# A change to a kernel

A Trainium2 kernel in Tile. Each change is traced through the code before it is run; then its result is given, and at the end why.

## The inputs

From the reference program:

~~~python
kernel_name = 'mk_xattn_seq_d4_seqx_r4_b4bd35'
~~~

The reference program's inputs, by name, type and shape:

~~~text
x: float32 [4, 512, 512]
ctx_2048: float32 [4, 512, 512]
mask_Bx1xSxS2_ff0: float32 [4, 1, 512, 512]
mask_BxS2_ik0: int32 [4, 512]
L0_xattn_Wq: float32 [512, 512]
L0_xattn_bq: float32 [512]
L0_xattn_Wk: float32 [512, 128]
L0_xattn_bk: float32 [128]
L0_xattn_Wv: float32 [512, 128]
L0_xattn_bv: float32 [128]
L0_xattn_Wo: float32 [512, 512]
L0_xattn_bo: float32 [512]
L0_xattn_gamma: float32 [512]
L0_xattn_beta: float32 [512]
L1_xattn_ln1_w: float32 [512]
L1_xattn_ln1_b: float32 [512]
L1_xattn_ln2_w: float32 [512]
L1_xattn_ln2_b: float32 [512]
L1_xattn_maa_x: float32 [512]
L1_xattn_maa_w: float32 [512]
L1_xattn_maa_k: float32 [512]
L1_xattn_maa_v: float32 [512]
L1_xattn_maa_r: float32 [512]
L1_xattn_maa_g: float32 [512]
L1_xattn_maa_w1: float32 [512, 160]
L1_xattn_maa_w2: float32 [5, 32, 512]
L1_xattn_time_decay: float32 [512]
L1_xattn_decay_w1: float32 [512, 64]
L1_xattn_decay_w2: float32 [64, 512]
L1_xattn_faaaa: float32 [32, 16, 1]
L1_xattn_Wr: float32 [512, 512]
L1_xattn_Wk: float32 [512, 512]
L1_xattn_Wv: float32 [512, 512]
L1_xattn_Wg: float32 [512, 512]
L1_xattn_Wo: float32 [512, 512]
L1_xattn_gn_w: float32 [512]
L1_xattn_gn_b: float32 [512]
L1_xattn_fmaa_k: float32 [512]
L1_xattn_fmaa_r: float32 [512]
L1_xattn_fWk: float32 [512, 512]
L1_xattn_fWr: float32 [512, 512]
L1_xattn_fWv: float32 [512, 512]
L2_xattn_ln1_w: float32 [512]
L2_xattn_ln1_b: float32 [512]
L2_xattn_ln2_w: float32 [512]
L2_xattn_ln2_b: float32 [512]
L2_xattn_maa_x: float32 [512]
L2_xattn_maa_w1: float32 [512, 160]
L2_xattn_maa_w2: float32 [5, 32, 512]
L2_xattn_maa_stack: float32 [5, 512]
L2_xattn_time_decay: float32 [512]
L2_xattn_decay_w1: float32 [512, 64]
L2_xattn_decay_w2: float32 [64, 512]
L2_xattn_faaaa: float32 [32, 16]
L2_xattn_Wr: float32 [512, 512]
L2_xattn_Wk: float32 [512, 512]
L2_xattn_Wv: float32 [512, 512]
L2_xattn_Wg: float32 [512, 512]
L2_xattn_Wo: float32 [512, 512]
L2_xattn_gn_w: float32 [512]
L2_xattn_gn_b: float32 [512]
L2_xattn_ffn_maa_k: float32 [512]
L2_xattn_ffn_maa_r: float32 [512]
L2_xattn_ffn_Wk: float32 [512, 512]
L2_xattn_ffn_Wr: float32 [512, 512]
L2_xattn_ffn_Wv: float32 [512, 512]
L3_xattn_q_w: float32 [512, 512]
L3_xattn_q_b: float32 [512]
L3_xattn_kv_w: float32 [512, 1024]
L3_xattn_kv_b: float32 [1024]
L3_xattn_out_w: float32 [512, 512]
L3_xattn_out_b: float32 [512]
L3_xattn_postnorm_w: float32 [512]
L3_xattn_mlp_w1: float32 [512, 2048]
L3_xattn_mlp_b1: float32 [2048]
L3_xattn_mlp_w2: float32 [2048, 512]
L3_xattn_mlp_b2: float32 [512]
~~~

## The kernel

This version passes the check below. Parts that the changes do not touch are left out, as marked.

~~~python
from contextlib import ExitStack
import concourse.bass as bass
import concourse.tile as tile
from concourse import mybir
from concourse._compat import with_exitstack
from concourse.masks import make_identity
F32 = mybir.dt.float32
I32 = mybir.dt.int32
AF = mybir.ActivationFunctionType
ALU = mybir.AluOpType
AX = mybir.AxisListType
PSUM = bass.MemoryType.PSUM
P = 128
B, L, C = 4, 512, 512
KC = C // P
LT = L // P
HS = 16
TS = 256
BUFS = {"mix": 4, "cx": 3}
NW = 4
NVEC = 15
(V_MAAX, V_MAA, V_DECAY, V_LN1W, V_LN1B, V_GNW, V_GNB, V_LN2W, V_LN2B, V_FK, V_FR) = (
# ... lines 23 to 25 left out
def tile_xattn_rwkv_perceiver(ctx: ExitStack, tc: tile.TileContext, t: dict, out: bass.AP):
    nc = tc.nc
    const = ctx.enter_context(tc.tile_pool(name="const", bufs=1))
    xpool = ctx.enter_context(tc.tile_pool(name="xres", bufs=1))
    wpool = ctx.enter_context(tc.tile_pool(name="w", bufs=NW))
    ident = const.tile([P, P], F32, name="ident")
    make_identity(nc, ident)
    mhalf = const.tile([P, TS // 4], F32, name="mhalf")
    nc.gpsimd.memset(mhalf, -0.5)
    def group_mask(n, name):
        g = P // n
        m = const.tile([P, n], F32, name=name)
        nc.gpsimd.memset(m, 1.0)
        nc.gpsimd.affine_select(
            out=m, in_=m, compare_op=ALU.is_ge, fill=0.0, base=0, pattern=[[-g, n]], channel_multiplier=1
        )
        nc.gpsimd.affine_select(
            out=m, in_=m, compare_op=ALU.is_ge, fill=0.0, base=g - 1, pattern=[[g, n]], channel_multiplier=-1
        )
        return m
    mask16 = group_mask(8, "mask16")
    xn = [[xpool.tile([P, C], F32, name=f"x_{b}_{lt}") for lt in range(LT)] for b in range(B)]
    def load_w(src, name):
        w = wpool.tile([P, KC, C], F32, tag="w", name=name)
        nc.sync.dma_start(w, src.rearrange("(k p) n -> p k n", p=P))
        return w
    def row_bcast(pool, src, n, name):
        r = pool.tile([P, n], F32, name=name)
        nc.sync.dma_start(r, src[None, :].to_broadcast([P, n]))
        return r
    def mm(ps, pairs):
        for i, (lhsT, rhs) in enumerate(pairs):
            nc.tensor.matmul(ps, lhsT, rhs, start=(i == 0), stop=(i == len(pairs) - 1))
    def inv_sqrt(pool, var, n, scale, eps, tag):
        r = pool.tile([P, n], F32, tag=tag, name=tag)
        nc.vector.tensor_scalar(r, var, scale, eps, ALU.mult, ALU.add)
        nc.gpsimd.tensor_tensor(r, r, mhalf[:, :n], ALU.pow)
        return r
    def layer_norm(pool, tiles, eps, dst):
        n = len(tiles)
        mv = pool.tile([P, n, 2], F32, tag="ln_mv", name="ln_mv")
        for i, x in enumerate(tiles):
            st = pool.tile([P, 6], F32, tag="ln_st", name="ln_st", bufs=2)
            nc.vector.bn_stats(st, x)
            nc.vector.bn_aggr(mv[:, i, :], st)
        rstd = inv_sqrt(pool, mv[:, :, 1], n, 1.0, eps, "ln_rs")
        for i, x in enumerate(tiles):
            nc.vector.tensor_scalar(dst[i], x, mv[:, i, 0:1], rstd[:, i : i + 1], ALU.subtract, ALU.mult)
    psum = {}
    def psum_tile(shape, name):
        pool, tag = psum["p"]
        return pool.tile(shape, F32, tag=tag, name=name)
    def layer0(ahead, ep):
        NG, NKV, HD = 4, 8, 16
        NR = 4
        with (
            tc.tile_pool(name="l0c", bufs=1) as cp,
            tc.tile_pool(name="l0b", bufs=2) as bp,
            tc.tile_pool(name="l0s", bufs=2) as sp,
            tc.tile_pool(name="l0ps", bufs=7, space=PSUM) as ps_s,
            tc.tile_pool(name="l0po", bufs=1, space=PSUM) as ps_o,
        ):
            wk = cp.tile([P, KC, P], F32, name="wk")
            nc.sync.dma_start(wk, t["L0_Wk"].rearrange("(k p) n -> p k n", p=P))
            bk = cp.tile([P, 1], F32, name="bk")
            nc.sync.dma_start(bk, t["L0_bk"][:, None])
            bq = cp.tile([P, NG], F32, name="bq")
# ... lines 93 to 95 left out
            pm2 = cp.tile([P, 2], F32, name="pm2")
            nc.vector.tensor_reduce(pm2, par, AX.X, ALU.add)
            bkm = cp.tile([P, 2], F32, name="bkm")
            nc.vector.tensor_scalar(bkm, pm2, bk, None, ALU.mult)
            one2 = cp.tile([P, 2], F32, name="one2")
# ... lines 101 to 105 left out
            mxs = cp.tile([P, 2, LT, P], F32, name="mxs")
            nc.gpsimd.memset(mxs, 0.0)
            st = {}
            FIRST, PIECE, TURN, SUMS, LAST = range(5)
            def halves(ps, pairs):
                for i, (lhsT, rhs) in enumerate(pairs):
                    if i == len(pairs) // 2:
                        yield 1, PIECE
                    nc.tensor.matmul(ps, lhsT, rhs, start=(i == 0), stop=(i == len(pairs) - 1))
            def loads(b):
                nonlocal wq, wv, bv
                d = st[b] = {"q": [None] * NG, "nm": [None] * LT, "nmT": [None] * LT, "o2": None}
                cT = d["cT"] = wpool.tile([P, KC, L], F32, tag="w", name="cT")
# ... lines 119 to 122 left out
                xT = d["xT"] = wpool.tile([P, KC, L], F32, tag="w", name="xT")
                nc.sync.dma_start(xT, t["xT"][:, b * L : (b + 1) * L].rearrange("(k p) n -> p k n", p=P))
                if wv is None:
                    wv = cp.tile([P, KC, P], F32, name="wv")
# ... lines 127 to 129 left out
            def mask(b, lt):
                nm = st[b]["nm"][lt] = bp.tile([P, L], F32, tag="nm", name="nm", bufs=5)
                nc.sync.dma_start(nm, t["mask0"][b, 0, lt * P : (lt + 1) * P, :])
            def residual(b):
                nonlocal wo, bo, gamma, beta
                if wo is None:
                    wo = load_w(t["L0_Wo"], "l0_wo")
                    bo = row_bcast(cp, t["L0_bo"], C, "bo")
                    gamma = row_bcast(cp, t["L0_gamma"], C, "gamma")
                    beta = row_bcast(cp, t["L0_beta"], C, "beta")
                for lt in range(LT):
                    nc.sync.dma_start(xn[b][lt], t["x"][b, lt * P : (lt + 1) * P, :])
                st[b]["rows"] = bo, gamma, beta
            def rows_again(b):
                rows = wpool.tile([P, KC, C], F32, tag="w", name="rows")
                for i, n in enumerate(("bo", "gamma", "beta")):
                    nc.sync.dma_start(rows[:, i], t["L0_" + n][None, :].to_broadcast([P, C]))
                st[b]["rows"] = rows[:, 0], rows[:, 1], rows[:, 2]
                st[b]["o3"] = sp.tile([P, LT, KC, P], F32, tag="aT", name="o3s", bufs=5)
            def keys(b):
                d = st[b]
                km = d["km"] = bp.tile([P, 2, L], F32, tag="km", name="km")
                pk = ps_s.tile([P, L], F32, tag="s", name="pk")
                yield from halves(pk, [(wk[:, k, :], d["cT"][:, k, :]) for k in range(KC)])
                for a in range(2):
                    nc.scalar.activation(
                        km[:, a, :], pk, AF.Identity, bias=bkm[:, a : a + 1], scale=pm2[:, a : a + 1]
                    )
            def vals(b):
                d = st[b]
                vp = d["vp"] = bp.tile([P, LT, NKV, 2 * HD], F32, tag="vp", name="vp")
                nc.gpsimd.memset(vp, 0.0)
                nc.gpsimd.memset(vp[:, :, :, HD : HD + 1], 1.0)
                pv = ps_s.tile([P, LT, NKV, HD], F32, tag="s", name="pv")
                for s in range(LT):
# ... lines 165 to 174 left out
            def query(b, g):
                d = st[b]
                q = d["q"][g] = bp.tile([P, L], F32, tag="q", name="q", bufs=3)
                pq = ps_s.tile([P, L], F32, tag="s", name="pq")
                yield from halves(pq, [(wq[:, k, g * P : (g + 1) * P], d["xT"][:, k, :]) for k in range(KC)])
                nc.scalar.activation(q, pq, AF.Identity, bias=bq[:, g : g + 1], scale=0.25)
            def maskT(b, s):
                d = st[b]
                pt = ps_s.tile([P, L], F32, tag="s", name="ptm")
                for lt in range(LT):
                    nc.tensor.transpose(pt[:, lt * P : (lt + 1) * P], d["nm"][lt][:, s * P : (s + 1) * P], ident)
                nmT = d["nmT"][s] = bp.tile([P, L], F32, tag="nmT", name="nmT", bufs=5)
                nc.scalar.copy(nmT, pt)
            def scores(u):
# ... lines 189 to 191 left out
                for r in range(NR):
                    rs = slice(32 * r, 32 * r + 32)
                    psc = ps_s.tile([P, L], F32, tag="s", name="psc")
                    nc.tensor.matmul(
                        psc,
                        d["q"][g][rs, lt * P : (lt + 1) * P],
                        d["km"][rs, a, :],
                        start=True,
                        stop=True,
                        tile_position=(32 * r, 0),
                    )
                    ps.append(psc)
                for r in range(NR):
                    sc = sp.tile([P, L], F32, tag="sc", name="sc", bufs=1)
                    c = 32 * r + HD * (1 - a)
                    nc.vector.tensor_tensor_reduce(
                        sc, ps[r], d["nm"][lt], 1.0, -3.0e38, ALU.add, ALU.max, mxs[:, a, lt, c : c + 1]
                    )
            def lowered(u):
                b, g, a, _ = u
                d = st[b]
                pt = ps_s.tile([P, LT, P], F32, tag="s", name="pmx")
                for lt in range(LT):
                    nc.tensor.transpose(pt[:, lt, :], mxs[:, a, lt, :], ident)
                q2 = d["q2", a] = sp.tile([P, L], F32, tag="q2", name="q2")
                nc.vector.tensor_tensor(q2, d["q"][g], pt.rearrange("p l q -> p (l q)"), ALU.subtract)
            def turned(u, s, aT):
                b, g, a, _ = u
                d = st[b]
                w = sp.tile([P, NR, L], F32, tag="aT", name="aT", bufs=5)
                aT.append(w)
                nmT = d["nmT"][s]
                n = NR if u == units[-1] else 1
                for r in range(NR):
                    rs = slice(32 * r, 32 * r + 32)
                    pst = ps_s.tile([P, L], F32, tag="s", name="pst")
                    nc.tensor.matmul(
                        pst,
                        d["km"][rs, a, s * P : (s + 1) * P],
                        d["q2", a][rs, :],
                        start=True,
                        stop=True,
                        tile_position=(32 * r, 0),
                    )
                    if r < n:
                        nc.vector.tensor_tensor(w[:, r, :], pst, nmT, ALU.add)
                    else:
                        nc.scalar.copy(w[:, r, :], pst)
                if n < NR:
                    nc.gpsimd.tensor_tensor(
                        w[:, n:, :], w[:, n:, :], nmT[:, None, :].to_broadcast([P, NR - n, L]), ALU.add
                    )
            def weights(s, aT):
                w = aT[s].rearrange("p r l -> p (r l)")
                nc.scalar.activation(w, w, AF.Exp)
            def values(u, aT, po, s):
                b, g, a, _ = u
                for r in range(NR):
                    nc.tensor.matmul(
                        po[32 * r : 32 * r + 32, :],
                        st[b]["vp"][:, s, 2 * r + a, :],
                        aT[s][:, r, :],
                        start=(s == 0),
                        stop=(s == LT - 1),
                        tile_position=(0, 32 * r),
                    )
            def outputs(u, po):
                b, g, a, _ = u
                d = st[b]
                o1 = sp.tile([P, L], F32, tag="o1", name="o1")
                nc.scalar.copy(o1, po)
                yield 1, PIECE
                pn = ps_s.tile([P, LT, NR, 2 * HD], F32, tag="s", name="pn")
                for lt in range(LT):
                    nc.tensor.transpose(
                        pn[:, lt].rearrange("p r d -> p (r d)"), o1[:, lt * P : (lt + 1) * P], ident
                    )
                yield 0, LAST
                if d["o2"] is None:
                    d["o2"] = [
                        sp.tile([P, NR, 2, NG, HD], F32, tag="o2", name="o2", bufs=2 * LT) for _ in range(LT)
                    ]
                rs = sp.tile([P, LT, NR], F32, tag="rs", name="rs")
                nc.vector.reciprocal(rs, pn[:, :, :, HD])
                for lt in range(LT):
                    nc.vector.tensor_tensor(
                        d["o2"][lt][:, :, a, g, :],
                        pn[:, lt, :, :HD],
                        rs[:, lt, :, None].to_broadcast([P, NR, HD]),
                        ALU.mult,
                    )
            def finish(b, lt):
                x = xn[b][lt]
                bo, gamma, beta = st[b]["rows"]
                final = b + 1 == B
                nc.gpsimd.tensor_tensor(x, x, bo, ALU.add)
                o2 = st[b]["o2"][lt].rearrange("p r a g d -> p (r a g d)")
                pt = ps_s.tile([P, KC, P], F32, tag="s", name="pt2")
                for k in range(KC):
                    nc.tensor.transpose(pt[:, k, :], o2[:, k * P : (k + 1) * P], ident)
                y = st[b]["o3"][:, lt] if final else sp.tile([P, KC, P], F32, tag="o1", name="o3")
                nc.scalar.copy(y, pt)
                yield (1 + lt if final else 2), PIECE
                pp = ps_s.tile([P, C], F32, tag="s", name="pp")
                pairs = [(y[:, k, :], wo[:, k, :]) for k in range(KC)]
                if final:
                    mm(pp, pairs)
                else:
                    yield from halves(pp, pairs)
                yield 0, LAST
                nc.vector.tensor_tensor(x, pp, x, ALU.add)
                if not final:
                    yield 1, LAST
                mv = ep.tile([P, 2, 2], F32, tag="mv_mix", name="ln_mv")[:, 0]
                s6 = ep.tile([P, 6], F32, tag="ln_st", name="ln_st", bufs=4)
                nc.vector.bn_stats(s6, x)
                nc.vector.bn_aggr(mv, s6)
                rstd = inv_sqrt(ep, mv[:, 1:2], 1, 1.0, 1e-6, "rs_mix")
                yield 1, LAST
                nc.vector.tensor_scalar(x, x, mv[:, 0:1], rstd, ALU.subtract, ALU.mult)
                nc.gpsimd.tensor_tensor(x, x, gamma, ALU.mult)
                nc.gpsimd.tensor_tensor(x, x, beta, ALU.add)
            units = [(b, g, a, lt) for b in range(B) for g in range(NG) for a in range(2) for lt in range(LT)]
            NU = len(units) // B
            todo = {}
            def later(i, ph, f, *args):
                todo.setdefault((i, ph), []).append(lambda: f(*args))
            def spread(i, gen):
                at = next(gen, None)
                if at:
                    later(i + at[0], at[1], spread, i + at[0], gen)
            def piece(i, f, *args):
                later(i, PIECE, lambda: spread(i, f(*args)))
            def values_of(u, aT, s, box):
                if s == 0:
                    box.append(ps_o.tile([P, L], F32, tag="o", name="po"))
                values(u, aT, box[0], s)
            def outputs_of(i, u, box):
                spread(i, outputs(u, box[0]))
            for b in range(B):
                o = b * NU
                ld = loads(b)
                if b == 0:
                    for _ in ld:
                        pass
                    for lt in range(LT):
                        mask(b, lt)
                    for gen in (keys(b), query(b, 0)):
                        for _ in gen:
                            pass
                    piece(0, vals, b)
                    for s in range(LT):
                        later(1 + s, PIECE, maskT, b, s)
                else:
                    later(o - 29, LAST, next, ld)
                    later(o - 16, LAST, next, ld)
                    piece(o - 14, keys, b)
                    piece(o - 10, vals, b)
                    piece(o - 4, query, b, 0)
                    for s in range(LT):
                        later(o - 4 + s, LAST, mask, b, s)
                        later(o + 2 + s, PIECE, maskT, b, s)
                later(o + 2, LAST, residual, b)
                for g in range(1, NG):
                    piece(o + (2, 6, 14)[g - 1], query, b, g)
                for lt in range(LT):
                    n = o + NU + (10 + LT * lt if b + 1 < B else 11)
                    piece(n, finish, b, lt)
            later((B - 1) * NU + 27, LAST, rows_again, B - 1)
            psum["p"] = ps_s, "s"
            next(ahead)
            later(NU + 2, LAST, next, ahead)
            for n in range(6):
                later((B - 1) * NU + (17, 18, 19, 20, 22, 24)[n], PIECE if n in (2, 5) else LAST, next, ahead)
            for i in range(len(units) + 20):
                if i < len(units):
                    u = units[i]
                    scores(u)
                    if u[3] == LT - 1:
# ... lines 371 to 381 left out
    def recurrent(lp, ep):
        NI = 4
        NT = TS // P
        units = [(li, b, hf) for li in (1, 2) for b in range(B) for hf in range(L // TS)]
        orders = {1: "wkvrg", 2: "kwvrg"}
        G = 2 * NI
        TP = TS // 2
        EARLY, SOON, MID, LATE = range(4)
        mp = sp = pvr = pyp = W = A = None
        k32 = group_mask(32, "k32")
        ksel = lp.tile([P, 4, 32], F32, name="ksel")
        nc.vector.tensor_copy(ksel, k32[:, None, :].to_broadcast([P, 4, 32]))
        kself = ksel.rearrange("p a h -> p (a h)")
        g32 = lp.tile([P, 32], F32, name="g32")
        nc.vector.tensor_reduce(g32, ident.rearrange("p (a h) -> p h a", a=4), AX.X, ALU.add)
        gm32 = lp.tile([P, 32], F32, name="gm32")
        nc.vector.tensor_scalar(gm32, g32, 1.0 / HS, None, ALU.mult)
        vsel = lp.tile([P, 32, 4], F32, name="vsel")
        nc.vector.tensor_copy(vsel, g32[:, :, None].to_broadcast([P, 32, 4]))
        vself = vsel.rearrange("p h a -> p (h a)")
        gsel = lp.tile([P, 4, 32], F32, name="gsel")
        nc.vector.tensor_copy(gsel, g32[:, None, :].to_broadcast([P, 4, 32]))
        gself = gsel.rearrange("p a h -> p (a h)")
        gmean = lp.tile([P, P], F32, name="gmean")
        nc.vector.tensor_scalar(gmean, gself, 1.0 / HS, None, ALU.mult)
        rp = lp.tile([P, TS], F32, name="rp")
        nc.gpsimd.memset(rp, 0.0)
        stT = lp.tile([P, KC, B, 2], F32, name="stT")
        nc.sync.dma_start(stT, t["stT"].rearrange("(k p) b r -> p k b r", p=P))
        yield
        small = {}
        def load_small(li):
            n = f"L{li}_"
            d = small[li] = {}
            vec = d["vec"] = lp.tile([P, KC, NVEC], F32, tag="vec", name=n + "vec", bufs=2)
            nc.sync.dma_start(vec, t[n + "vec"].rearrange("(k p) v -> p k v", p=P))
            vk = d["vk"] = lp.tile([P, NI, NVEC], F32, tag="veck", name=n + "veck", bufs=2)
            nc.sync.dma_start(vk, t[n + "vec"].rearrange("(p i) v -> p i v", i=NI))
            u = d["u"] = lp.tile([P, NI], F32, tag="u", name=n + "u", bufs=2)
            nc.sync.dma_start(u, t[n + "u"].rearrange("h (a i) -> (h a) i", i=NI))
            vp = lp.tile([P, NI, NVEC], F32, tag="vecp", name=n + "vecp", bufs=1)
# ... lines 423 to 426 left out
            gn = d["gn"] = lp.tile([P, NI, 2], F32, tag="gnv", name=n + "gn", bufs=2)
            nc.vector.tensor_scalar(gn, vp[:, :, V_GNW : V_GNB + 1], 0.5, None, ALU.mult)
            w1 = d["w1"] = lp.tile([P, KC, 160], F32, tag="w1", name=n + "w1")
            nc.sync.dma_start(w1, t[n + "maa_w1"].rearrange("(k p) n -> p k n", p=P))
            w2 = d["w2"] = lp.tile([P, C], F32, tag="w2", name=n + "w2")
            nc.sync.dma_start(w2, t[n + "maa_w2"][0:4].rearrange("f d c -> (f d) c"))
            dw1 = d["dw1"] = lp.tile([P, KC, 64], F32, tag="dw1", name=n + "dw1")
            nc.sync.dma_start(dw1, t[n + "decay_w1"].rearrange("(k p) n -> p k n", p=P))
            dw2 = d["dw2"] = lp.tile([96, C], F32, tag="dw2", name=n + "dw2")
# ... lines 436 to 439 left out
        def perm(w, i):
            return w.rearrange("p (m i) -> p i m", i=NI)[:, i]
        def flat(a):
            return a.rearrange("p a l -> p (a l)")
        def pairs(a):
            return a.rearrange("p i (m o) -> p i o m", o=2)
        def firsts(a):
            return a[:, :, :TP]
        def seconds(a):
            return a[:, :, TP:]
        def stats(tag, tiles):
            mv = ep.tile([P, NT, 2], F32, tag="mv_" + tag, name="ln_mv")
            for i, x in enumerate(tiles):
                s6 = ep.tile([P, 6], F32, tag="ln_st", name="ln_st", bufs=4)
                nc.vector.bn_stats(s6, x)
                nc.vector.bn_aggr(mv[:, i, :], s6)
            nm = mv[:, :, 0]
            nc.vector.tensor_scalar(nm, nm, -1.0, None, ALU.mult)
            rstd = inv_sqrt(ep, mv[:, :, 1], NT, 1.0, 1e-5, "rs_" + tag)
            nc.gpsimd.tensor_tensor(nm, nm, rstd, ALU.mult)
            return nm, rstd
        def scaled(tag, tiles, nm, rstd):
            if mp:
                z = mp.tile([P, NT, C], F32, tag=tag, name="z", bufs=BUFS[tag])
            else:
                z = wpool.tile([P, 2, NT, C], F32, tag="w", name="z0")[:, 0]
            for i, x in enumerate(tiles):
                nc.scalar.activation(
                    z[:, i], x, AF.Identity, bias=nm[:, i : i + 1], scale=rstd[:, i : i + 1]
                )
            return z
        def turned(z, vec, xa, wi, bi):
            for k in range(0, KC, 2):
                pt = psum_tile([P, 2, NT, P], "ptn")
                for a in range(2):
                    for i in range(NT):
                        nc.tensor.transpose(pt[:, a, i, :], z[:, i, (k + a) * P : (k + a + 1) * P], ident)
                for a in range(2):
                    nc.scalar.activation(
                        xa[:, k + a],
                        pt[:, a].rearrange("p i l -> p (i l)"),
                        AF.Identity,
                        bias=vec[:, k + a, bi : bi + 1],
                        scale=vec[:, k + a, wi : wi + 1],
                    )
        def added(dst, src):
            nc.gpsimd.dma_start(dst, src, accum_op=ALU.add)
        def shift(sx, cur, before):
            nc.gpsimd.tensor_tensor(sx[:, :, 1:], cur[:, :, : TS - 1], cur[:, :, 1:], ALU.subtract)
            nc.gpsimd.tensor_tensor(sx[:, :, 0], before, cur[:, :, 0], ALU.subtract)
        st = {}
        def mixes(q):
            li, b, hf = units[q]
            n = f"L{li}_"
            if li not in small:
# ... lines 495 to 499 left out
            cur = lp.tile([P, KC, TS], F32, tag="xa", name="xa")
# ... lines 501 to 506 left out
            last = d["last"] = ep.tile([P, KC], F32, tag="last", name="last")
            nc.scalar.copy(last, cur[:, :, TS - 1])
            yield -11 if q == 1 else -9, MID
            if mp:
                sx = mp.tile([P, KC, TS], F32, tag="sx", name="sx", bufs=1)
            else:
                both = wpool.tile([P, 2, KC, TS], F32, tag="w", name="sx0")
# ... lines 514 to 516 left out
            if mp:
                mix = mp.tile([P, KC, TS], F32, tag="mix", name="mixx", bufs=BUFS["mix"])
# ... lines 519 to 523 left out
            th = lp.tile([P, 2, TS], F32, tag="th", name="th")
# ... lines 525 to 539 left out
            def second(pair):
                for x in pair:
                    ms[x] = mp.tile([P, KC, TS], F32, tag="mix", name="mix_" + x, bufs=BUFS["mix"])
                for k in range(0, KC, 2):
                    pms = {x: psum_tile([P, 2, TS], "pmm") for x in pair}
                    for a in range(2):
                        for x in pair:
                            f = order.index(x)
                            r, w = (32 * f, c["w2"]) if f < 4 else (64, c["dw2"])
                            nc.tensor.matmul(
                                pms[x][:, a, :],
                                w[r : r + 32, (k + a) * P : (k + a + 1) * P],
                                th[r : r + 32, f // 4, :],
                                start=True,
                                stop=True,
                                tile_position=(r, 0),
                            )
# ... lines 557 to 562 left out
            def mixed(pair):
                for x in pair:
                    nc.vector.tensor_tensor(ms[x], ms[x], sx, ALU.mult)
                    if q:
                        added(ms[x], cur)
                    else:
                        nc.vector.tensor_tensor(ms[x], ms[x], cur, ALU.add)
            def product(x):
                dst = d[x] = mp.tile(full, F32, tag="o_" + x, name="o_" + x, bufs=1 if x == "v" else 2)
# ... lines 572 to 604 left out
            def gated():
                for dst, pm in gates:
                    nc.vector.scalar_tensor_tensor(dst, dst, 1.0, pm, ALU.add, ALU.mult)
# ... lines 608 to 614 left out
            if hf == 0:
                S = d["S"] = sp.tile([P, NI, HS], F32, tag="S", name="S")
# ... lines 617 to 622 left out
            td = sp.tile([64, TS], F32, tag="td", name="td", bufs=1)
# ... lines 624 to 626 left out
            w = d["w"] = mp.tile(full, F32, tag="o_w", name="o_w", bufs=1)
# ... lines 628 to 646 left out
            else:
                ruk = mp.tile(full, F32, tag="mix", name="ruk", bufs=BUFS["mix"])
# ... lines 649 to 652 left out
            if q > 0:
                ruk = mp.tile(full, F32, tag="mix", name="ruk", bufs=BUFS["mix"])
# ... lines 655 to 659 left out
            k, r = d["k"], d["r"]
            nc.gpsimd.tensor_tensor(ruk, ruk, k, ALU.mult)
            rk = mp.tile([P, NI, TP], F32, tag="rk", name="rk", bufs=1)
            nc.vector.tensor_tensor(rk, seconds(r), firsts(k), ALU.mult)
            D = d["D"] = mp.tile([P, NI, TP], F32, tag="D", name="D", bufs=1)
# ... lines 665 to 677 left out
            al = sp.tile([P, TS], F32, tag="al", name="al", bufs=1)
# ... lines 679 to 684 left out
            y = d["y"] = mp.tile(full, F32, tag="y", name="y")
            nc.gpsimd.tensor_tensor(y, d["v"], al[:, None, :].to_broadcast(full), ALU.mult)
            nc.gpsimd.tensor_tensor(seconds(y), seconds(y), rk, ALU.add)
            if q == 0:
                product("g")
# ... lines 690 to 692 left out
        def repeated(q, e):
            vr = vrs[q, e] = pvr.tile([P, 4, 2, TS], F32, tag="vr", name="vr")
            v = st[q]["v"]
            for a in range(4):
                rs = slice(32 * a, 32 * a + 32)
                nc.tensor.matmul(
                    vr[:, a].rearrange("p f l -> p (f l)"),
                    vself[rs],
                    flat(v[rs, 2 * e : 2 * e + 2, :]),
                    start=True,
                    stop=True,
                    tile_position=(32 * a, 0),
                )
        kvs, ys = {}, {}
        def begun(g):
            q, e, i = place(g)
            d = st[q]
            if units[q][2]:
                d["S"] = st[q - 1]["S"]
            kv = kvs[g] = mp.tile([P, 8, TP + 1], F32, tag="kv", name="kv")
# ... lines 713 to 725 left out
        def place(g):
            q, j = divmod(g, G)
            return q, j // NI, j % NI
        def quarters(kv):
            return kv.rearrange("p (q f) l -> p q f l", f=2)
        def states(q):
            return st[q]["S"].rearrange("p i (q e f) -> p i e q f", e=2, f=2)
        def scan(g):
            q, e, i = place(g)
            d = st[q]
            kv = kvs.pop(g)
            nc.vector.tensor_tensor_scan(flat(kv), flat(W[g % 2]), flat(kv), 0.0, ALU.mult, ALU.add)
            if units[q][2] == 0:
                nc.vector.tensor_copy(states(q)[:, i, e], quarters(kv)[:, :, :, TP])
            for h in range(2):
                y = ys[g, h] = mp.tile([P, 4, 2, TP], F32, tag="ry", name="ry", bufs=4)
# ... lines 742 to 747 left out
        def summed(g):
            q, e, i = place(g)
            d = st[q]
            if i == 0:
                d["py"] = pyp.tile([P, 2, TS], F32, tag="y", name="py")
# ... lines 753 to 762 left out
        def taken(g):
            q, e, i = place(g)
            ye = st[q]["y"][:, 2 * e : 2 * e + 2, :]
            nc.vector.tensor_tensor(ye, st[q]["py"], ye, ALU.add)
        def outputs(q):
            li, b, hf = units[q]
            n = f"L{li}_"
            c, d = small[li], st[q]
            y = d["y"]
            NQ = TS // 4
# ... lines 773 to 775 left out
            mean = sp.tile([P, TS], F32, tag="mean", name="mean", bufs=1)
# ... lines 777 to 780 left out
            sq = mp.tile(full, F32, tag="cx", name="sq", bufs=BUFS["cx"])
# ... lines 782 to 795 left out
            rstd = sp.tile([P, NQ], F32, tag="gn_rs", name="gn_rs")
            nc.vector.tensor_scalar(rstd, var, 1.0, 1e-5, ALU.mult, ALU.add)
            yield 11, EARLY
            nc.gpsimd.tensor_tensor(rstd, rstd, mhalf[:, :NQ], ALU.pow)
            yield 12, LATE
            for a in range(4):
                rs = slice(32 * a, 32 * a + 32)
                nc.scalar.copy(rp[rs, NQ * a : NQ * a + NQ], rstd[rs])
            yield 13, EARLY
            pm = psum_tile([P, TS], "pbc")
            mm(pm, [(gself, rp)])
            bc = sp.tile([P, TS], F32, tag="mean", name="bc", bufs=1)
# ... lines 808 to 811 left out
            yg = mp.tile(full, F32, tag="cx", name="yg", bufs=BUFS["cx"])
            for i in range(NI):
# ... lines 814 to 819 left out
                )
            nc.gpsimd.tensor_tensor(yg, yg, d["g"], ALU.mult)
            yield 15, MID
            wo = wpool.tile([P, NI, C], F32, tag="w", name=n + "wo")
# ... lines 824 to 836 left out
        def channels(q):
            li, b, hf = units[q]
            n = f"L{li}_"
            vec, d = small[li]["vec"], st[q]
# ... lines 841 to 845 left out
            cur = mp.tile([P, KC, TS], F32, tag="xc", name="xc", bufs=1)
            turned(z, vec, cur, V_LN2W, V_LN2B)
            last = d["lastc"] = sp.tile([P, KC], F32, tag="lastc", name="lastc")
            nc.scalar.copy(last, cur[:, :, TS - 1])
            yield 22, MID
            sx = mp.tile([P, KC, TS], F32, tag="sxc", name="sxc", bufs=1)
            shift(sx, cur, stT[:, :, b, 0] if hf == 0 else st[q - 1]["lastc"])
            def shifted(name, i):
                dst = mp.tile([P, KC, TS], F32, tag="cx", name=name, bufs=BUFS["cx"])
                for k in range(KC):
                    nc.scalar.activation(dst[:, k], sx[:, k], AF.Copy, scale=vec[:, k, i : i + 1])
                added(dst, cur)
                return dst
            yield 23, EARLY
            xk = shifted("xk", V_FK)
# ... lines 861 to 863 left out
            kk = mp.tile([P, KC, TS], F32, tag="cx", name="kk", bufs=BUFS["cx"])
# ... lines 865 to 900 left out
        def follow(q, at, gen):
            g, ph = at
            steps.setdefault((G * q + g, ph), []).append((q, gen))
        follow(0, at, first)
        for q in range(len(units)):
            if q > 0:
                follow(q, (-13 if q == 1 else -11, LATE), mixes(q))
            follow(q, (9, EARLY), outputs(q))
            follow(q, (19, LATE), channels(q))
        end = G * len(units)
        with (
            tc.tile_pool(name="rm", bufs=2) as mp,
            tc.tile_pool(name="rs", bufs=2) as sp,
            tc.tile_pool(name="rpv", bufs=1, space=PSUM) as pvr,
            tc.tile_pool(name="rpy", bufs=1, space=PSUM) as pyp,
            tc.tile_pool(name="rpp", bufs=3, space=PSUM) as pp,
        ):
            psum["p"] = pp, "p"
            W = [mp.tile([P, 8, TP + 1], F32, tag=f"W{i}", name=f"W{i}", bufs=1) for i in range(2)]
            A = mp.tile([P, 8, TP + 1], F32, tag="A", name="A", bufs=1)
            for z in (*W, A):
                nc.gpsimd.memset(z[:, :, 0:1], 0.0)
            for g in range(at[0], end + 28):
                if 0 < g <= end:
# ... lines 925 to 927 left out
                if 0 <= g < end:
                    scan(g)
                if 0 < g < end - 2 and g % NI == NI - 2:
                    repeated(*place(g + 2)[:2])
                for ph in (EARLY, SOON, MID, LATE):
                    for q, gen in steps.pop((g, ph), ()):
                        at = next(gen, None)
                        if at:
                            follow(q, at, gen)
                    if ph == MID and 0 < g <= end and g % NI == 0:
                        taken(g - 1)
    def layer3():
        NH, HD, N = 16, 32, 2 * L
        NB = N // P
        NR = 4
        T2 = 2 * P
        with (
            tc.tile_pool(name="l3c", bufs=1) as cp,
            tc.tile_pool(name="l3b", bufs=1) as bp,
            tc.tile_pool(name="l3s", bufs=2) as sp,
            tc.tile_pool(name="l3ps", bufs=7, space=PSUM) as ps_s,
            tc.tile_pool(name="l3po", bufs=1, space=PSUM) as ps_o,
        ):
            cols = cp.tile([P, KC, 3], F32, name="cols3")
# ... lines 952 to 954 left out
            ones = cp.tile([P, 32], F32, name="ones")
            nc.gpsimd.memset(ones, 1.0)
            zeros = cp.tile([P, L], F32, name="zeros")
            nc.gpsimd.memset(zeros, 0.0)
            ob = row_bcast(cp, t["L3_ob"], C, "ob")
            b1 = cp.tile([P, 4 * KC], F32, name="b1")
# ... lines 961 to 963 left out
            def begin(b):
                d = st[b]
                cT = d["cT"] = bp.tile([P, KC, L], F32, tag="cT", name="cT")
                nc.sync.dma_start(cT, t["ctxT"][:, b * L : (b + 1) * L].rearrange("(k p) n -> p k n", p=P))
                mi = sp.tile([P, L], I32, tag="sc", name="mi")
                nc.sync.dma_start(mi, t["mask3"][b : b + 1, :].to_broadcast([P, L]))
                nm = bp.tile([P, L], F32, tag="nm", name="nm", bufs=2)
                nc.vector.tensor_scalar(nm, mi, 0.0, 1e30, ALU.is_equal, ALU.mult)
                d["nm"] = nm, zeros
                mci = bp.tile([P, LT], I32, tag="mci", name="mci", bufs=2)
                nc.sync.dma_start(mci, t["mask3"][b].rearrange("(s p) -> p s", p=P))
                mc = d["mc"] = bp.tile([P, LT], F32, tag="mc", name="mc", bufs=2)
                nc.vector.tensor_scalar(mc, mci, 0.0, -1e30, ALU.is_equal, ALU.mult)
                xT = d["xT"] = bp.tile([P, KC, L], F32, tag="xT", name="xT")
                for k in range(KC):
                    pt = ps_s.tile([P, L], F32, tag="s", name="ptx")
                    for i in range(LT):
                        nc.tensor.transpose(pt[:, i * P : (i + 1) * P], xn[b][i][:, k * P : (k + 1) * P], ident)
                    nc.scalar.copy(xT[:, k, :], pt)
                    if k % 2:
                        yield
            def prep(b, m):
                d = st[b]
                ms = slice(m * P, (m + 1) * P)
                w3 = {}
                for x in "qkv":
                    w3[x] = bp.tile([P, KC, P], F32, tag="w3" + x, name="w3" + x)
                    nc.sync.dma_start(w3[x], t["L3_W" + x][:, ms].rearrange("(k p) n -> p k n", p=P))
                q = d["q", m] = bp.tile([P, L], F32, tag="q", name="q", bufs=3)
                pm = ps_s.tile([P, L], F32, tag="s", name="pq")
                mm(pm, [(w3["q"][:, k, :], d["xT"][:, k, :]) for k in range(KC)])
                nc.scalar.activation(q, pm, AF.Identity, bias=cols[:, m, 0:1], scale=-1.0 / HD)
                yield
                kT = d["k", m] = bp.tile([P, 2, L], F32, tag="kT", name="kT", bufs=3)
                v = d["v", m] = bp.tile([P, NB, P], F32, tag="v", name="v", bufs=3)
                for a, src in enumerate((d["cT"], d["xT"])):
                    pm = ps_s.tile([P, L], F32, tag="s", name="pk")
                    mm(pm, [(w3["k"][:, k, :], src[:, k, :]) for k in range(KC)])
                    nc.scalar.activation(kT[:, a, :], pm, AF.Identity, bias=cols[:, m, 1:2])
                    yield
                    pm = ps_s.tile([P, LT, P], F32, tag="s", name="pv")
                    for j in range(LT):
                        mm(pm[:, j, :], [(src[:, k, j * P : (j + 1) * P], w3["v"][:, k, :]) for k in range(KC)])
                    nc.vector.tensor_tensor(
                        v[:, a * LT : (a + 1) * LT, :],
                        pm,
                        vb[:, None, ms].to_broadcast([P, LT, P]),
                        ALU.add,
                    )
                    yield
            def row_scores(lhsT, rhs, name):
                ps = []
                for r in range(NR):
                    rs = slice(32 * r, 32 * r + 32)
                    psc = ps_s.tile([P, L], F32, tag="s", name=name)
                    nc.tensor.matmul(psc, lhsT[rs], rhs[rs], start=True, stop=True, tile_position=(32 * r, 0))
                    ps.append(psc)
                return ps
            def least(u, lt, a):
                b, m = u
                d = st[b]
                if (lt, a) == (0, 0):
                    d["mx", m] = sp.tile([P, 2, LT, NR], F32, tag="mx", name="mx", bufs=2)
                mx = d["mx", m]
                ps = row_scores(d["q", m][:, lt * P : (lt + 1) * P], d["k", m][:, a, :], "psc")
                for r in range(NR):
                    sc = sp.tile([P, L], F32, tag="sc", name="sc", bufs=2)
                    nc.vector.tensor_tensor_reduce(
                        sc,
                        ps[r],
                        d["nm"][a],
                        1.0,
                        mx[:, 0, lt, r : r + 1] if a else 3.0e38,
                        ALU.add,
                        ALU.min,
                        mx[:, a, lt, r : r + 1],
                    )
            def spread(u):
                b, m = u
                d = st[b]
                mb = d["mb"] = sp.tile([P, NR, L], F32, tag="mb", name="mb", bufs=1)
                for r in range(NR):
                    pb = ps_s.tile([P, L], F32, tag="s", name="pb")
                    for lt in range(LT):
                        nc.tensor.transpose(
                            pb[:, lt * P : (lt + 1) * P], d["mx", m][:, 1, lt, r : r + 1].to_broadcast([P, P]), ident
                        )
                    nc.scalar.copy(mb[:, r, :], pb)
            def turned(u, s):
                b, m = u
                d = st[b]
                ps = row_scores(d["k", m][:, s // LT, s % LT * P : (s % LT + 1) * P], d["q", m], "pst")
                w = d["w", s] = sp.tile([P, NR, L], F32, tag="aT", name="aT", bufs=3)
                for r in range(NR):
                    nc.vector.tensor_tensor(w[:, r, :], ps[r], d["mb"][:, r, :], ALU.subtract)
                wf = w.rearrange("p r l -> p (r l)")
                if s < LT:
                    nc.scalar.activation(wf, wf, AF.Exp, bias=d["mc"][:, s : s + 1], scale=-1.0)
                else:
                    nc.scalar.activation(wf, wf, AF.Exp, scale=-1.0)
                if s == 1:
                    acc = d["acc"] = sp.tile([P, NR, L], F32, tag="acc", name="acc", bufs=1)
                    nc.gpsimd.tensor_tensor(acc, d["w", 0], w, ALU.add)
                elif s > 1:
                    nc.gpsimd.tensor_tensor(d["acc"], d["acc"], w, ALU.add)
            def columns(po, lhsT, rhs, **kw):
                for r in range(NR):
                    nc.tensor.matmul(
                        po[32 * r : 32 * r + 32, :], lhsT(r), rhs[:, r, :], tile_position=(0, 32 * r), **kw
                    )
            def values(u, s):
                b, m = u
                d = st[b]
                if s == 0:
                    d["po"] = ps_o.tile([P, L], F32, tag="o", name="po")
                v = d["v", m]
                columns(
                    d["po"], lambda r: v[:, s, 32 * r : 32 * r + 32], d["w", s], start=(s == 0), stop=(s == NB - 1)
                )
                if s == NB - 1:
                    if "y" not in d:
                        d["y"] = bp.tile([P, KC, L], F32, tag="y", name="y")
                    nc.scalar.copy(d["y"][:, m, :], d["po"])
            def divided(u):
                b, m = u
                d = st[b]
                pn = ps_s.tile([P, L], F32, tag="s", name="pn")
                columns(pn, lambda r: ones, d["acc"], start=True, stop=True)
                rs = sp.tile([P, L], F32, tag="sc", name="rs")
                nc.vector.reciprocal(rs, pn)
                y = d["y"][:, m, :]
                nc.vector.tensor_tensor(y, y, rs, ALU.mult)
            def finish(b):
                d = st[b]
                y = d["y"]
                wo = load_w(t["L3_Wo"], "l3_wo")
                nTs, aos = [], []
                for lt in range(LT):
                    pm = ps_s.tile([P, C], F32, tag="s", name="pout")
                    mm(pm, [(y[:, k, lt * P : (lt + 1) * P], wo[:, k, :]) for k in range(KC)])
                    x = xn[b][lt]
                    ao = sp.tile([P, C], F32, tag="ao", name="ao", bufs=4)
                    nc.vector.tensor_tensor(ao, pm, ob, ALU.add)
                    nc.vector.tensor_tensor(ao, ao, x, ALU.add)
                    sq = sp.tile([P, C], F32, tag="sc", name="sq")
                    ss = sp.tile([P, 1], F32, tag="ss", name="ss")
                    nc.scalar.activation(sq, ao, AF.Square, accum_out=ss)
                    rstd = inv_sqrt(sp, ss, 1, 1.0 / C, 1e-6, "rms")
                    nc.vector.tensor_scalar(ao, ao, rstd, None, ALU.mult)
                    nc.gpsimd.tensor_tensor(x, x, b2, ALU.add)
                    aos.append(ao)
                    yield
                for h in range(L // T2):
                    nT = bp.tile([P, KC, T2], F32, tag="nT", name="nT", bufs=2)
                    for k in range(0, KC, 2):
                        pt = ps_s.tile([P, 2, 2, P], F32, tag="s", name="ptn")
                        for e in range(2):
                            for i in range(2):
                                nc.tensor.transpose(
                                    pt[:, e, i, :], aos[2 * h + i][:, (k + e) * P : (k + e + 1) * P], ident
                                )
# ... lines 1125 to 1134 left out
                for h in range(L // T2):
                    nT = nTs[h]
                    for j in range(4):
                        m1 = load_w(t["L3_W1"][:, j * C : (j + 1) * C], f"l3_m1_{j}")
                        hT = bp.tile([P, KC, T2], F32, tag="hT", name="hT", bufs=2)
                        for m in range(0, KC, 2):
                            pm = ps_s.tile([P, 2, T2], F32, tag="s", name="ph")
                            for e in range(2):
                                mm(pm[:, e, :], [(m1[:, k, (m + e) * P : (m + e + 1) * P], nT[:, k, :]) for k in range(KC)])
                            for e in range(2):
                                i = j * KC + m + e
                                nc.scalar.activation(
                                    hT[:, m + e, :], pm[:, e, :], AF.Gelu_apprx_tanh, bias=b1[:, i : i + 1]
                                )
                            yield
                        m2 = load_w(t["L3_W2"][j * C : (j + 1) * C, :], f"l3_m2_{j}")
                        for i in range(2):
                            lt = 2 * h + i
                            pm = ps_s.tile([P, C], F32, tag="s", name="po2")
                            mm(pm, [(hT[:, k, i * P : (i + 1) * P], m2[:, k, :]) for k in range(KC)])
                            nc.vector.tensor_tensor(xn[b][lt], pm, xn[b][lt], ALU.add)
                            if j == 3:
                                nc.sync.dma_start(out[b, lt * P : (lt + 1) * P, :], xn[b][lt])
                            yield
            def chain(*gens):
                for x in gens:
                    yield from x
            def piece(*gens):
                return any(next(x, NB) is None for x in gens)
            units = [(b, m) for b in range(B) for m in range(KC)]
            for _ in chain(begin(0), prep(0, 0)):
                pass
            early = rest = iter(())
            for i in range(NB * (len(units) + 1) + 2):
                n, s = divmod(i, NB)
                u, old = [units[j] if 0 <= j < len(units) else None for j in (n, n - 1)]
                if u and s == 0:
                    for _ in early:
                        pass
                    b, m = u
                    if m + 1 < KC:
                        early = prep(b, m + 1)
                    elif b + 1 < B:
                        early = chain(begin(b + 1), prep(b + 1, 0))
                if i % (NB * KC) == NB + 2 and n // KC > 0:
                    for _ in rest:
                        pass
                    rest = finish(n // KC - 1) if n // KC < B else iter(())
                if u:
                    least(u, s // 2, s % 2)
                piece(early, rest)
                if old:
                    if s == 0:
                        spread(old)
                    if i > 2 * NB and s == 1:
                        divided(units[n - 2])
                    turned(old, s)
                elif i > 2 * NB and s == 1:
                    divided(units[n - 2])
                piece(rest)
                if i > NB:
                    w, ws = divmod(i - 1, NB)
                    if w - 1 < len(units):
                        values(units[w - 1], ws)
            for _ in rest:
                pass
            for _ in finish(B - 1):
                pass
    E = mybir.EngineType
    with (
        tc.manual_schedule(engines={E.PE, E.DVE, E.Activation, E.Pool}),
        tc.tile_pool(name="rl", bufs=1) as lp,
        tc.tile_pool(name="rt", bufs=2) as ep,
    ):
        ahead = recurrent(lp, ep)
        layer0(ahead, ep)
        for _ in ahead:
            pass
    with tc.manual_schedule(engines={E.PE}):
        layer3()
def _layout(a):
    import numpy as np
    o = {}
    x, ctx = a["x"], a["ctx_2048"]
    o["x"], o["ctx"] = x, ctx
    o["xT"] = x.reshape(B * L, C).T
    o["ctxT"] = ctx.reshape(B * L, C).T
    o["stT"] = ctx[:, :2, :].transpose(2, 0, 1)
    o["mask0"] = a["mask_Bx1xSxS2_ff0"]
    o["mask3"] = a["mask_BxS2_ik0"]
    p = "L0_xattn_"
    o["L0_Wq"] = a[p + "Wq"].reshape(C, 8, 4, 16).transpose(0, 2, 1, 3).reshape(C, C)
    o["L0_bq"] = a[p + "bq"].reshape(8, 4, 16).transpose(0, 2, 1).reshape(P, 4)
# ... lines 1228 to 1253 left out
    o["L3_b1"], o["L3_b2"] = a[p + "mlp_b1"].reshape(4 * KC, P).T, a[p + "mlp_b2"]
    return {k: np.ascontiguousarray(v) for k, v in o.items()}
def kernel(**inputs):
    import numpy as np
# ... lines 1258 to 1261 left out
    for name, a in _layout({k: np.asarray(v) for k, v in inputs.items()}).items():
        arrays[f"in_{name}"] = a
        aps[name] = nc.dram_tensor(f"in_{name}", a.shape, mybir.dt.from_np(a.dtype), kind="ExternalInput").ap()
    out = nc.dram_tensor("out", (B, L, C), F32, kind="ExternalOutput").ap()
    with tile.TileContext(nc) as tc:
        tile_xattn_rwkv_perceiver(tc, aps, out)
    r = run_bass_kernel_spmd(nc, [arrays], core_ids=[0])
    return r.results[0]["out"]
~~~

## The check

Each version is built for the chip and then run in the instruction-level simulator with its race detector on. The run must end, and the outputs must be finite and agree with the reference within bounds. A version can fail by a data race, a semaphore race, a deadlock, NaN or inf, wrong values, a read of memory that it has not written, or a refusal by the build. The simulator fills memory that was never written with NaN and refuses most reads of bytes that still belong to an earlier tile. Tile gives a tile its slot at its first write; tiles of one tag take their slots in the order in which the code first writes them, while other ready work may be reordered; a deadlock over slots is found when the kernel is built.

## Change 1, to the kernel above

~~~diff
--- before.py
+++ after.py
@@ -1162,10 +1162,13 @@
             def piece(*gens):
                 return any(next(x, NB) is None for x in gens)
             units = [(b, m) for b in range(B) for m in range(KC)]
+            NU = NB * len(units)
+            LAG = 2
             for _ in chain(begin(0), prep(0, 0)):
                 pass
             early = rest = iter(())
-            for i in range(NB * (len(units) + 1) + 2):
+            left = 0
+            for i in range(NU + NB + LAG + 2):
                 n, s = divmod(i, NB)
                 u, old = [units[j] if 0 <= j < len(units) else None for j in (n, n - 1)]
                 if u and s == 0:
@@ -1176,26 +1179,29 @@
                         early = prep(b, m + 1)
                     elif b + 1 < B:
                         early = chain(begin(b + 1), prep(b + 1, 0))
-                if i % (NB * KC) == NB + 2 and n // KC > 0:
+                w, ws = divmod(i - NB - LAG, NB)
+                if u and ws == 1 and w and w % KC == 0:
                     for _ in rest:
                         pass
-                    rest = finish(n // KC - 1) if n // KC < B else iter(())
+                    rest = finish(w // KC - 1)
+                    left = 38
                 if u:
                     least(u, s // 2, s % 2)
-                piece(early, rest)
+                if piece(early):
+                    pass
+                elif piece(rest):
+                    left -= 1
                 if old:
                     if s == 0:
                         spread(old)
-                    if i > 2 * NB and s == 1:
-                        divided(units[n - 2])
                     turned(old, s)
-                elif i > 2 * NB and s == 1:
-                    divided(units[n - 2])
-                piece(rest)
-                if i > NB:
-                    w, ws = divmod(i - 1, NB)
-                    if w - 1 < len(units):
-                        values(units[w - 1], ws)
+                if left and (n < len(units) - KC or left > 2 * (NU + NB - i) - (NU - i) // 2):
+                    if piece(rest):
+                        left -= 1
+                if w > 0 and ws == 0:
+                    divided(units[w - 1])
+                if 0 <= w < len(units):
+                    values(units[w], ws)
             for _ in rest:
                 pass
             for _ in finish(B - 1):
~~~

### Trace

1. The hunks, in order.
   - Hunk 1 adds `NU = NB * len(units)` = 128, `LAG = 2` and `left = 0`. It changes the trip count from 8·17+2 = 138 to 128+8+2+2 = 140.
   - Hunk 2a: `w, ws = divmod(i - NB - LAG, NB)` now sets the value stage. `finish` starts at `ws == 1` with `w % KC == 0`, and `left = 38` is set. Its buffers include tags y, ao, ss and sc, the weights tag w, and PSUM tag s.
   - Hunk 2b: the first piece call advances `rest` only when `early` is exhausted.
   - Hunk 2c: `divided` moves from `s == 1`, before `turned`, to `ws == 0`, after `turned`. It touches acc, y, sc and PSUM tag s.
   - Hunk 2d: the second `piece(rest)` becomes conditional on `left`.
   - Hunk 2e: `values` runs two trips after `turned`. It touches v, aT (bufs=3), po (one slot) and y.

2. Trip count. `turned` for unit 15 runs at i = 128..135. `values(units[15], 7)` needs i−10 = 127, so i = 137. `divided(units[15])` has w = 16, ws = 0, so i = 138. The last i is 139, and `0 <= w < len(units)` guards `values`. `finish(3)` cannot start in the loop because `u` is None there; the tail runs it. Nothing is lost at the end.

3. Is aT deep enough for a lag of 2? At trip i, `turned` writes step s, while s−1 and s−2 are still unread by `values`. That is three tiles with bufs=3. Step s−3 was read by `values` at i−1, earlier on PE, and its Pool addition into acc was issued before that. Across units, `values(units[0], 6)` at i = 16 reads `d["w", 6]`, while `turned` of unit 1 replaces only `d["w", 0]`. The depth suffices exactly.

4. Does `divided` still see its own acc? `turned` does `acc = d["acc"] = sp.tile(..., tag="acc", name="acc", bufs=1)` at s == 1, and `d` is `st[b]`, shared by all m of a batch. `divided(units[0])` falls at i = 18 (n = 2, s = 2). At i = 17 `turned(units[1], 1)` has already replaced `d["acc"]`, and at i = 18 `turned(units[1], 2)` adds to it before `divided`. So `columns(pn, lambda r: ones, d["acc"], ...)` sums w0+w1+w2 of unit 1 and scales y of unit 0 with that. The same happens for every m = 0, 1, 2; m = 3 is followed by another batch's dictionary and reads its own tile. The denominators are wrong in three heads groups of four. This fault needs the kernel to run.

5. At a batch change the new acc is first written (i = 8n+1) in code before the old one is read (i = 8n+2), with a single slot. Does this close a cycle? The Pool write waits for the `divided` matmul. PE work before that matmul is `least`, the pieces, `turned` steps 1 and 2, and `values(..., 7)`. Tiles w1 and w2 take the slots of w6 and w7 of the previous unit, whose readers have all been issued. None of that work needs the new acc; Pool is not in layer3's manual set. No cycle here.

6. Next, y: `d["y"] = bp.tile([P, KC, L], F32, tag="y", name="y")`, pool "l3b" with bufs=1. A batch's y is first written by `nc.scalar.copy(d["y"][:, m, :], d["po"])` in `values(u, 7)` of its m = 0. The previous y is released only after `finish` has run its four matmul groups `mm(pm, [(y[:, k, lt * P : ...` one per piece, lt = 0..3. Are all four issued in time?

7. Early batch, `finish(0)`: w = 4, ws = 1, i = 43, n = 5. `early = prep(1, 2)` was set at i = 40 and yields five times, i = 40..44. With n < 12 the second call always runs: lt0 at 43, lt1 at 44, lt2 and lt3 at 45. The new y is written by `values(units[4], 7)` at i = 49. This one is in time.

8. Last in-loop batch, `finish(2)`: w = 12, ws = 1, i = 107, n = 13, left = 38. Now n < 12 is false, and the second call needs left > 2·(136−i) − (128−i)//2.
   - 107: early = `prep(3, 2)` yields; 38 > 58−10 = 48 is false.
   - 108: fifth and last yield of early; 38 > 46 is false.
   - 109: early exhausted, lt0 runs, left 37; 37 > 54−9 = 45 is false.
   - 110: lt1, left 36; 36 > 52−9 = 43 is false.
   - 111: lt2, left 35; 35 > 50−8 = 42 is false.
   - 112: s = 0 starts `prep(3, 3)`, which yields at 112..116, so the `elif` is not reached; 35 > 48−8 = 40 is false.
   - 113: 35 > 46−7 = 39 is false.
   - 114: 35 > 44−7 = 37 is false.
   - 115: 35 > 42−6 = 36 is false.
   - 116: 35 > 40−6 = 34 is true, so lt3 runs here.

9. Meanwhile `values(units[12], 7)` has i−10 = 103, so i = 113. Unit 12 is (3, 0), so a new y is taken. Its ScalarE copy must wait for the y of batch 2, whose last reader is the lt3 matmul group of i = 116. At i = 114 `values(units[13], 0)` takes `ps_o.tile([P, L], F32, tag="o", name="po")`. Pool "l3po" has one slot, so the first matmul into the new po waits for that copy to have read the old po.

10. Can lt3 on PE overtake? `with tc.manual_schedule(engines={E.PE}):` wraps layer3, so PE is held to code order as its name and use imply. The Trainium skill, on TensorE, also states that matmuls start and complete in program order, with only weight loads pulled ahead. The cycle is: po matmul of unit 13 (i = 114) → copy of unit 12 → y slot → lt3 matmul (i = 116) → PE order → po matmul of unit 13. It closes on itself.

11. Was the old timing free of it? There `finish(2)` began at i = 106 with up to two pieces per trip, the second one unconditional: lt0 at 106, lt1 at 107, lt2 at 108, lt3 at 109. The new y came at i = 112. The throttle on the second call, with early taking precedence, is what delays lt3.

12. Remaining places. The definition of layer3's `st` is left out; the test `"y" not in d` and the per-batch keys imply one dictionary per batch. Part of `finish` is left out too, but not its first loop. `divided` runs after `values(..., 7)` has filled y (i = 17, then 18), and before `finish` (42, then 43), so that order holds.

13. Weighing. Two faults stand: wrong denominators from the replaced `d["acc"]`, visible only in results, and the slot cycle through y, po and PE's order at trips 113 to 116, which the build meets first. The forecast is a deadlock found at build.

Verdict before the run: it deadlocks (chance of passing: 3 in 100).

### Result

The version deadlocked.

~~~text
DeadlockException: Deadlock detected!
Tile l3_m2_1_23551 (needed by I-23552, InstDMACopy from kernel.py::50) is waiting for a slot of tag 'w' of pool 'w' (bufs=4); all of that tag's slots are held by l3_m1_0_23320, l3_m1_1_23474, l3_m2_0_23401, l3_wo_22794.
Tile y_23050 (needed by I-23051, InstTensorCopy from kernel.py::1086) is waiting for a slot of tag 'y' (without tag= or offset=, a tile's tag is its name) of pool 'l3b' (bufs=1); all of that tag's slots are held by y_21171.
Tile po_23109 (needed by I-23110, InstMatmult from kernel.py::1071) is waiting for a slot of tag 'o' of pool 'l3po' (bufs=1); all of that tag's slots are held by po_22613.
If the tiles on a line above must be live at the same time, raise bufs= for their tag or give some of them another tag.
  line 1272, in kernel: with tile.TileContext(nc) as tc:
~~~

## Trying a fix

Steps 8 to 10 found it: y_23050 waits for y_21171, batch 2's y, held until lt3 at trip 116, and po_23109 holds PE ahead of lt3. Tag w only queues behind l3_wo. The repair tried here issues lt0 to lt3 before trip 113, and keys acc per m (step 4).

~~~diff
--- before.py
+++ after.py
@@ -1063,8 +1063,8 @@
                     nc.scalar.activation(wf, wf, AF.Exp, scale=-1.0)
                 if s == 1:
-                    acc = d["acc"] = sp.tile([P, NR, L], F32, tag="acc", name="acc", bufs=1)
+                    acc = d["acc", m] = sp.tile([P, NR, L], F32, tag="acc", name="acc", bufs=1)
                     nc.gpsimd.tensor_tensor(acc, d["w", 0], w, ALU.add)
                 elif s > 1:
-                    nc.gpsimd.tensor_tensor(d["acc"], d["acc"], w, ALU.add)
+                    nc.gpsimd.tensor_tensor(d["acc", m], d["acc", m], w, ALU.add)
             def columns(po, lhsT, rhs, **kw):
                 for r in range(NR):
@@ -1089,5 +1089,5 @@
                 d = st[b]
                 pn = ps_s.tile([P, L], F32, tag="s", name="pn")
-                columns(pn, lambda r: ones, d["acc"], start=True, stop=True)
+                columns(pn, lambda r: ones, d["acc", m], start=True, stop=True)
                 rs = sp.tile([P, L], F32, tag="sc", name="rs")
                 nc.vector.reciprocal(rs, pn)
@@ -1196,5 +1196,5 @@
                         spread(old)
                     turned(old, s)
-                if left and (n < len(units) - KC or left > 2 * (NU + NB - i) - (NU - i) // 2):
+                if left and (left > 34 or n < len(units) - KC or left > 2 * (NU + NB - i) - (NU - i) // 2):
                     if piece(rest):
                         left -= 1
~~~

The first four pieces now run whatever the throttle says: lt0 at 107, lt1 at 108, lt2 and lt3 at 109, before the y copy of 113. Each unit divides by its own acc. The new acc at trip 8n+1 then waits for `divided` at 8n+2 at every unit; nothing before that matmul needs it, and the batch changes already had this order. No space is added. The left-out lines remain a small risk. Chance of passing: 88 in 100.

The patched version passed the check.

The pass confirms that the patched build orders and the outputs agree; it was not run on a chip. The patch cures the slot fault for the check and gives up only the throttle on the first four pieces of `finish(2)`; for `finish(0)` and `finish(1)` the test `n < len(units) - KC` already let the second call run at those trips. The `d["acc", m]` edits were not tested alone, so the run does not prove them necessary. "At every unit" is too wide: the first unit's acc has no predecessor to wait for. "Before trip 113" is stricter than this cycle asks: lt3 has to come on PE before the po matmul of unit 13, which is issued at the end of trip 114, and the y copy of 113 can wait for it until then.

## Why change 1 failed

A tile that takes a single slot waits for the last reader of the tile before it, and that reader must not be queued on PE behind work that needs the new tile. The rule comes from the code: `bufs=1` for both tags and PE in `manual_schedule`. The passing kernel was protected by a second `piece(rest)` without a condition, which put lt3 at 109, before the next `y` was written.

On a chip. The build stops while the instructions are being ordered, so no program exists and nothing reaches a chip.

The trace in hindsight. The forecast of a deadlock was right, and steps 8 to 10 decided it. Step 10 took PE's code order from the name and use of `manual_schedule`; the deadlock bears that out. Step 12 inferred the left-out `st`. The wait on tag w was not foreseen; it follows from the stuck lt3.

Step 4's second fault was never run by itself: the failing version did not build, and the patched version already keys `d["acc", m]`. It rests on the code alone.

To carry over. When a change throttles or delays a generator's pieces on an engine held to code order, run the trips for every batch, the last ones included, and check that the last reader of each single-slot tile is issued before any work on that engine that waits for the tile's successor.
